# A change to a kernel

A Trainium2 kernel in Tile. Each change is traced through the code before it is run; then its result is given, and at the end why.

## The inputs

From the reference program:

~~~python
kernel_name = 'mk_decoder_preln_d1_seqx_r4_e43b97'
~~~

The reference program's inputs, by name, type and shape:

~~~text
x: float32 [16, 112, 512]
ctx_2048: float32 [16, 375, 512]
mask_BxS2_ik0: int32 [16, 375]
L0_attn_Wq: float32 [512, 512]
L0_attn_Wk: float32 [512, 512]
L0_attn_Wv: float32 [512, 512]
L0_attn_Wo: float32 [512, 512]
L0_attn_Wdown: float32 [32, 32]
L0_attn_Wup: float32 [32, 32]
L0_xattn_Wq: float32 [512, 512]
L0_xattn_bq: float32 [512]
L0_xattn_Wk: float32 [512, 512]
L0_xattn_bk: float32 [512]
L0_xattn_Wv: float32 [512, 512]
L0_xattn_bv: float32 [512]
L0_xattn_Wo: float32 [512, 512]
L0_xattn_bo: float32 [512]
L0_xattn_ln_gamma: float32 [512]
L0_xattn_ln_beta: float32 [512]
L0_xattn_residual_scale: float32 []
L0_ffn_W1: float32 [2048, 512]
L0_ffn_W2: float32 [512, 2048]
L0_ffn_W3: float32 [2048, 512]
~~~

## The kernel

This version passes the check below. Parts that the changes do not touch are left out, as marked.

~~~python
import math
from contextlib import ExitStack
import concourse.bass as bass
import concourse.tile as tile
from concourse import mybir
from concourse.bass import ds, ts
from concourse.masks import make_identity
from concourse._compat import with_exitstack
F32 = mybir.dt.float32
I32 = mybir.dt.int32
U8 = mybir.dt.uint8
AF = mybir.ActivationFunctionType
ALU = mybir.AluOpType
AX = mybir.AxisListType
P = 128
B, S, D = 16, 112, 512
S2 = 375
NT = B * S
TT = NT // P
C = D // P
H, DH = 16, 32
HG = 4
KC = 3
KP = S2 // KC
FF = 2048
FC = FF // P
GB = 4
GT = GB * S
NG = B // GB
EPS = 1e-5
LIM = 1e4
SCALE = 1.0 / math.sqrt(DH)
CLIP = 50.0 * math.sqrt(DH)
FB = 2 * P
# ... lines 35 to 62 left out
):
    nc = tc.nc
    keep = ctx.enter_context(tc.tile_pool(name="keep", bufs=1))
    ps = ctx.enter_context(tc.tile_pool(name="ps", bufs=2, space=bass.MemoryType.PSUM))
    def psum(tag, bufs, shape):
        return ps.tile(shape, F32, tag=tag, bufs=bufs, name=tag)
    ident = keep.tile([P, P], F32, name="ident")
    make_identity(nc, ident)
    eps_t = keep.tile([P, 1], F32, name="eps_t")
    nc.gpsimd.memset(eps_t, EPS)
    ones = keep.tile([P, DH], F32, name="ones")
    nc.gpsimd.memset(ones, 1.0)
    xr = keep.tile([P, TT, D], F32, name="xr")
    xyT = keep.tile([P, C, NT], F32, name="xyT")
# ... lines 77 to 79 left out
    lnp = both.enter_context(tc.tile_pool(name="lnp", bufs=2))
    def ln_stats(src, mv, k):
        st = lnp.tile([P, 6], F32, tag="st", name="st")
        nc.vector.bn_stats(st, src)
        nc.vector.bn_aggr(mv[:, k, :], st)
    def ln_rstd(mv, n):
        rstd = lnp.tile([P, TT], F32, tag="rstd", name="rstd")
        nc.scalar.activation(rstd[:, :n], mv[:, :n, 1], AF.Sqrt, bias=eps_t)
        nc.vector.reciprocal(rstd[:, :n], rstd[:, :n])
        return rstd
    def normalise(dst, src, mv, rstd, k):
        nc.vector.tensor_scalar(
            dst, src, mv[:, k, 0:1], rstd[:, k : k + 1], op0=ALU.subtract, op1=ALU.mult
        )
    def nan_clean(dst, src, fin):
        nc.gpsimd.tensor_scalar(dst, src, LIM, -LIM, op0=ALU.min, op1=ALU.max)
        nc.vector.tensor_scalar(fin, src, 0.0, 0.0, op0=ALU.mult, op1=ALU.is_equal)
        nc.vector.scalar_tensor_tensor(
            dst, in0=src, scalar=0.0, in1=dst, op0=ALU.max, op1=ALU.min
        )
        nc.vector.copy_predicated(dst, fin, src)
    def nan_clean_bounded(dst, src):
        nc.gpsimd.tensor_scalar(dst, src, LIM, -LIM, op0=ALU.min, op1=ALU.max)
        nc.vector.scalar_tensor_tensor(
            dst, in0=src, scalar=0.0, in1=dst, op0=ALU.max, op1=ALU.min
        )
    def to_features(src, t):
        tr = psum("mm", 2, [P, C, P])
        for c in range(C):
            nc.tensor.transpose(tr[:, c, :], src[:, ts(c, P)], ident)
        nc.scalar.copy(xyT[:, :, ts(t, P)], tr)
    def project_tokens(w, t):
        acc = psum("mm", 2, [P, D])
        for c in range(C):
            nc.tensor.matmul(
                acc, xyT[:, c, ts(t, P)], w[:, c, :], start=(c == 0), stop=(c == C - 1)
            )
        return acc
    def score_pair(rows):
        t = psum("sc", 2, [P, 2, 512])
        return t, t[:rows, :, : HG * S].rearrange("p i (j s) -> p i j s", j=HG)
    def weighted_values(y, sums, v, es, first, last):
        n = v.shape[0]
        for j in range(C):
# ... lines 124 to 136 left out
    def store_features(y, sums, b, scale):
        r = lnp.tile([P, C, S], F32, tag="r", name="r", bufs=1)
        nc.vector.reciprocal(r, sums)
        nc.vector.scalar_tensor_tensor(
            xyT[:, :, ts(b, S)], in0=y, scalar=scale, in1=r, op0=ALU.mult, op1=ALU.mult
        )
    def whole_tiles(g):
        return range((g * GT) // P, ((g + 1) * GT) // P)
    xw = both.enter_context(tc.tile_pool(name="xw", bufs=1))
    w_xq = xw.tile([P, C, D], F32, name="w_xq")
    w_xk = xw.tile([P, C, D], F32, name="w_xk")
    w_xv = xw.tile([P, C, D], F32, name="w_xv")
    w_xo = xw.tile([P, C, D], F32, name="w_xo")
    with ExitStack() as scope:
        sw = scope.enter_context(tc.tile_pool(name="sw", bufs=1))
        wq = sw.tile([P, C, D], F32, name="wq")
        wk = sw.tile([P, C, D], F32, name="wk")
        wv = sw.tile([P, C, D], F32, name="wv")
        wo = sw.tile([P, C, D], F32, name="wo")
        bd_down = sw.tile([P, P], F32, name="bd_down")
        bd_up = sw.tile([P, P], F32, name="bd_up")
# ... lines 158 to 162 left out
        with tc.tile_pool(name="raw", bufs=2) as raw:
            for src, dst in ((a_wq, wq), (a_wk, wk), (a_wv, wv), (a_wo_t, wo)):
                w = raw.tile([P, C, D], F32, tag="w", name="w")
# ... lines 166 to 182 left out
        qk = scope.enter_context(tc.tile_pool(name="qk", bufs=2))
        att = scope.enter_context(tc.tile_pool(name="att", bufs=4))
        mv1 = lnp.tile([P, TT, 2], F32, tag="mv", name="mv1")
# ... lines 186 to 188 left out
        for t in range(TT):
            xn = lnp.tile([P, D], F32, tag="xn", name="xn")
            normalise(xn, xr[:, t, :], mv1, rstd1, t)
            to_features(xn, t)
        for g in range(NG):
            qT = qk.tile([P, C, GT], F32, tag="qT", name="qT")
            kT = qk.tile([P, C, GT], F32, tag="kT", name="kT")
# ... lines 196 to 208 left out
            for bl in range(GB):
# ... lines 210 to 219 left out
                v = att.tile([S, H, DH], F32, tag="v", name="v", bufs=5)
                nc.scalar.copy(v.rearrange("p h r -> p (h r)"), acc[:S, :])
                vs.append(v)
            for bl in range(GB):
# ... lines 224 to 236 left out
                for _, sc in scs:
                    mx = att.tile([S, 2, HG], F32, tag="mx", name="mx")
                    nc.vector.tensor_reduce(mx, sc, AX.X, ALU.max)
                    e = att.tile([S, 2, HG, S], F32, tag="e", name="e", bufs=3)
# ... lines 241 to 244 left out
                    for i in range(2):
# ... lines 246 to 248 left out
                        eT = att.tile([S, HG, S], F32, tag="eT", name="eT", bufs=8)
# ... lines 250 to 256 left out
            mv = lnp.tile([P, TT, 2], F32, tag="mv", name="mv2")
# ... lines 258 to 262 left out
            for k, t in enumerate(tiles):
                xn = lnp.tile([P, D], F32, tag="xn", name="xn")
                normalise(xn, xr[:, t, :], mv, rstd, k)
                hs = lnp.tile([P, D], F32, tag="hs", name="hs")
                nan_clean_bounded(hs, xn)
                to_features(hs, t)
    with ExitStack() as scope:
        xc = scope.enter_context(tc.tile_pool(name="xc", bufs=1))
        xp = scope.enter_context(tc.tile_pool(name="xp", bufs=2))
        bq = xc.tile([P, C], F32, name="bq")
        bk = xc.tile([P, C], F32, name="bk")
        nc.scalar.dma_start(out=bq, in_=c_bq)
        nc.scalar.dma_start(out=bk, in_=c_bk)
        rows = {}
        for name, src in (("bv", c_bv), ("bo", c_bo), ("gamma", c_gamma), ("beta", c_beta)):
            rows[name] = xc.tile([P, D], F32, name=name)
            nc.scalar.dma_start(out=rows[name], in_=src.partition_broadcast(P))
        rs = xc.tile([P, 1], F32, name="rs")
        nc.scalar.dma_start(out=rs, in_=c_rs.partition_broadcast(P))
        nc.vector.tensor_scalar(rs, rs, 0.0, 0.3, op0=ALU.max, op1=ALU.min)
        mi = xc.tile([KP, B * KC], I32, name="mi")
        nc.scalar.dma_start(out=mi, in_=mask_t)
        hi = xc.tile([KP, B * KC], F32, name="hi")
        nc.vector.tensor_scalar(hi, mi, 0.5, 2.0 * CLIP, op0=ALU.is_gt, op1=ALU.mult)
        nc.vector.tensor_scalar(hi, hi, -CLIP, None, op0=ALU.add)
        zero = xc.tile([KP, B * KC], F32, name="zero")
        nc.vector.tensor_scalar(zero, hi, 0.0, None, op0=ALU.min)
        def queries(g):
            qT = xp.tile([P, C, GT], F32, tag="qT", name="qT")
            for j in range(C):
                acc = psum("mm", 2, [P, D])
                for c in range(C):
                    nc.tensor.matmul(
                        acc[:, :GT],
                        w_xq[:, c, ts(j, P)],
                        xyT[:, c, ts(g, GT)],
                        start=(c == 0),
                        stop=(c == C - 1),
                    )
                raw = xp.tile([P, GT], F32, tag="qraw", name="raw")
                nc.scalar.activation(raw, acc[:, :GT], AF.Identity, bias=bq[:, j : j + 1])
                fin = xp.tile([P, GT], U8, tag="qfin", name="fin")
                nan_clean(qT[:, j, :], raw, fin)
            return qT
        def keys_values(b):
            craw = xp.tile([P, C, S2], F32, tag="craw", name="craw", bufs=1)
            nc.sync.dma_start(out=craw, in_=ctx_t[b])
            cT = xp.tile([P, C, S2], F32, tag="cT", name="cT")
            for half in range(2):
                fin = xp.tile([P, 2, S2], U8, tag="cfin", name="fin")
                nan_clean(cT[:, ts(half, 2), :], craw[:, ts(half, 2), :], fin)
            kT = xp.tile([P, C, S2], F32, tag="kT", name="kT")
            for half in range(2):
                raw = xp.tile([P, 2, S2], F32, tag="kraw", name="raw")
# ... lines 317 to 330 left out
                fin = xp.tile([P, 2, S2], U8, tag="cfin", name="fin")
                nan_clean(kT[:, ts(half, 2), :], raw, fin)
            v = xp.tile([KP, KC, H, DH], F32, tag="v", name="v")
            for kc in range(KC):
# ... lines 335 to 343 left out
                raw = xp.tile([KP, H, DH], F32, tag="vraw", name="raw")
# ... lines 345 to 347 left out
                fin = xp.tile([KP, H, DH], U8, tag="vfin", name="fin")
                nan_clean(v[:, kc, :, :], raw, fin)
            return kT, v
        def attend(b, qT, kT, v):
# ... lines 352 to 354 left out
            for kc in range(KC):
# ... lines 356 to 368 left out
                for _, sc in scs:
                    e = xp.tile([KP, 2, HG, S], F32, tag="e", name="e", bufs=5)
# ... lines 371 to 383 left out
        for g in range(NG):
# ... lines 385 to 391 left out
            mvd = lnp.tile([P, TT, 2], F32, tag="mv", name="mvd")
            deltas = []
            for k, t in enumerate(tiles):
                acc = project_tokens(w_xo, t)
                raw = lnp.tile([P, D], F32, tag="xn", name="raw")
                nc.vector.tensor_tensor(raw, acc, rows["bo"], ALU.add)
                d = xp.tile([P, D], F32, tag="d", name="d", bufs=4)
                fin = lnp.tile([P, D], U8, tag="fin", name="fin")
# ... lines 400 to 404 left out
            mv = lnp.tile([P, TT, 2], F32, tag="mv", name="mv3")
# ... lines 406 to 408 left out
                nc.gpsimd.tensor_tensor(d, d, rows["gamma"], ALU.mult)
# ... lines 410 to 413 left out
            for k, t in enumerate(tiles):
                xn = lnp.tile([P, D], F32, tag="hs", name="xn")
# ... lines 416 to 418 left out
    fw = ctx.enter_context(tc.tile_pool(name="fw", bufs=1))
    w1 = fw.tile([P, C, FF], F32, name="w1")
    w3 = fw.tile([P, C, FF], F32, name="w3")
    w2 = fw.tile([P, FC, D], F32, name="w2")
# ... lines 423 to 428 left out
    hp = ctx.enter_context(tc.tile_pool(name="hp", bufs=2))
    with tc.tile_pool(name="had", bufs=2) as had:
        h_a = had.tile([P, P], F32, tag="h", name="h_a")
        nc.vector.tensor_copy(h_a, ident)
        n = 1
        while n < P:
            h_b = had.tile([P, P], F32, tag="h", name="h_b")
# ... lines 436 to 441 left out
        for c in range(FC):
            raw = had.tile([P, D], F32, tag="raw", name="raw")
# ... lines 444 to 448 left out
        while n < FC:
            for m in range(0, FC, 2 * n):
                for u in range(0, n, 2):
# ... lines 452 to 454 left out
                    diff = had.tile([P, 2, D], F32, tag="diff", name="diff")
# ... lines 456 to 459 left out
    for f in range(NT // FB):
        hT = hp.tile([P, FC, FB], F32, tag="hT", name="hT")
        for c in range(FC):
# ... lines 463 to 472 left out
            gate = hp.tile([P, FB], F32, tag="gate", name="gate")
            nc.scalar.activation(gate, up[:, 0, :FB], AF.Silu)
            nc.vector.tensor_tensor(hT[:, c, :], up[:, 1, :FB], gate, ALU.mult)
        for k in range(FB // P):
# ... lines 477 to 482 left out
            o = hp.tile([P, D], F32, tag="o", name="o")
            nc.vector.tensor_tensor(o, acc, xr[:, t, :], ALU.add)
            nc.sync.dma_start(out=out[ts(t, P), :], in_=o)
class Filler:
    def __init__(self):
        self.queue = []
        self.owed = 0.0
    def add(self, *pieces):
        self.queue.extend(pieces)
    def fill(self, us):
        self.owed += us
        while self.queue and self.owed > 0:
            took = next(self.queue[0], None)
            if took is None:
                self.queue.pop(0)
            else:
                self.owed -= took
    def drain(self):
        self.owed = 0.0
        self.fill(1e9)
        self.owed = 0.0
@with_exitstack
def finite_layer(
    ctx: ExitStack,
    tc: tile.TileContext,
# ... lines 508 to 511 left out
    a_wq: bass.AP,
    a_wk: bass.AP,
    a_wv: bass.AP,
    a_wo_t: bass.AP,
# ... lines 516 to 532 left out
):
    nc = tc.nc
    keep = ctx.enter_context(tc.tile_pool(name="keep", bufs=1))
    banks = ExitStack()
    ps = {"": banks.enter_context(tc.tile_pool(name="ps", bufs=2, space=bass.MemoryType.PSUM))}
    wt = ctx.enter_context(tc.tile_pool(name="wt", bufs=8))
    ln = ctx.enter_context(tc.tile_pool(name="ln", bufs=2))
    ev = ExitStack()
    bigp = ev.enter_context(tc.tile_pool(name="bigp", bufs=4))
    evp = ev.enter_context(tc.tile_pool(name="evp", bufs=4))
    def psum(tag, shape, bufs=2):
        return ps[""].tile(shape, F32, tag=tag, bufs=bufs, name=tag)
    def weight(name):
        return wt.tile([P, C, D], F32, tag="w", name=name)
    def big(name):
        return bigp.tile([P, C, GT], F32, tag="big", name=name)
    def pair(name, tag="e", bufs=3):
        return evp.tile([P, 2, HG, S], F32, tag=tag, name=name, bufs=bufs)
    def values(name):
        return evp.tile([P, H, DH], F32, tag="v", name=name, bufs=5)
    def row(name):
        return ln.tile([P, D], F32, tag="row", name=name, bufs=4)
    raws = [weight(n) for n in ("raw_q", "raw_k", "raw_v")]
    wq, wk, wv, wo = (weight(n) for n in ("wq", "wk", "wv", "wo"))
    xk = weight("xk")
    def load_weight(w, src):
        nc.sync.dma_start(out=w, in_=src.rearrange("(c p) n -> p c n", p=P))
    xr = keep.tile([P, TT, D], F32, name="xr")
    def load_x(tiles):
        n = len(tiles)
        nc.sync.dma_start(
            out=xr[:, tiles[0] : tiles[0] + n, :],
            in_=x[ds(tiles[0] * P, n * P), :].rearrange("(t p) n -> p t n", p=P),
        )
    read = [range(0, 4), range(4, 7), range(7, 11), range(11, 14)]
    whole = [range((g * GT) // P, ((g + 1) * GT) // P) for g in range(NG)]
    small = keep.tile([P, 2, DH], F32, name="small")
    nc.scalar.dma_start(out=small[:, 0, :], in_=a_down.unsqueeze(0).to_broadcast([HG, DH, DH]))
    nc.gpsimd.dma_start(out=small[:, 1, :], in_=a_up_t.unsqueeze(0).to_broadcast([HG, DH, DH]))
    load_x(read[0])
    load_weight(raws[0], a_wq)
    load_weight(raws[1], a_wk)
    load_weight(raws[2], a_wv)
    load_x(read[1])
    load_weight(wo, a_wo_t)
    load_x(read[2])
    load_x(read[3])
    load_weight(xk, c_wk_t)
    ident = keep.tile([P, P], F32, name="ident")
    make_identity(nc, ident)
    ones = keep.tile([P, P], F32, name="ones")
    nc.gpsimd.memset(ones, 1.0)
    bd = [keep.tile([P, P], F32, name=f"bd{k}") for k in range(2)]
    bdm = [keep.tile([P, P], F32, name=f"bdm{k}") for k in range(2)]
    for k in range(2):
        nc.gpsimd.memset(bd[k], 0.0)
        for i in range(HG):
            nc.scalar.copy(bd[k][ts(i, DH), ts(i, DH)], small[ts(i, DH), k, :])
    xyT = keep.tile([P, C, NT], F32, name="xyT")
    seen = keep.tile([P, 4 * TT * 2 + (B + B // 2) * C], F32, name="seen")
    mv = seen[:, : 4 * TT * 2].rearrange("p (l t s) -> p l t s", l=4, s=2)
    ssq = seen[:, 4 * TT * 2 :].rearrange("p (b j) -> p b j", j=C)
    bq = keep.tile([P, C], F32, name="bq")
    bk = keep.tile([P, C], F32, name="bk")
    bv = keep.tile([P, C], F32, name="bv")
    nc.gpsimd.dma_start(out=bq, in_=c_bq)
    nc.gpsimd.dma_start(out=bk, in_=c_bk)
    nc.gpsimd.dma_start(out=bv, in_=c_bv.rearrange("(c p) -> p c", p=P))
    rows = {}
    for name, src in (("bo", c_bo), ("gamma", c_gamma)):
        rows[name] = keep.tile([P, D], F32, name=name)
        nc.gpsimd.dma_start(out=rows[name], in_=src.partition_broadcast(P))
    rs = keep.tile([P, 1], F32, name="rs")
    nc.gpsimd.dma_start(out=rs, in_=c_rs.partition_broadcast(P))
    nc.gpsimd.tensor_scalar(rs, rs, 0.0, 0.3, op0=ALU.max, op1=ALU.min)
    rs2 = keep.tile([P, 1], F32, name="rs2")
    nc.gpsimd.tensor_tensor(rs2, rs, rs, ALU.mult)
    mi = keep.tile([KP, B * KC], I32, name="mi")
    nc.gpsimd.dma_start(out=mi, in_=mask_t)
    hi = keep.tile([KP, B * KC], F32, name="hi")
    nc.gpsimd.tensor_scalar(hi, mi, 0.5, 2.0 * CLIP, op0=ALU.is_gt, op1=ALU.mult)
    nc.gpsimd.tensor_scalar(hi, hi, -CLIP, None, op0=ALU.add)
    def stats(src, l, t):
        st = ln.tile([P, 6], F32, tag="st", name="st")
        nc.vector.bn_stats(st, src)
        nc.vector.bn_aggr(mv[:, l, t, :], st)
    def rstd_of(l, tiles, scale=1.0):
        n = len(tiles)
        t = ln.tile([P, 4, HG], F32, tag="rstd", name="rstd", bufs=4)
        v, u, y = (t[:, k, :n] for k in range(3))
        nc.vector.tensor_scalar(
            v, mv[:, l, tiles[0] : tiles[-1] + 1, 1], scale, EPS, op0=ALU.mult, op1=ALU.add
        )
        nc.vector.tensor_scalar(
            u.bitcast(I32), v.bitcast(I32), 1, None, op0=ALU.logical_shift_right
        )
        nc.vector.tensor_scalar(
            y.bitcast(I32), u.bitcast(I32), -1, 0x5F3759DF, op0=ALU.mult, op1=ALU.add
        )
        for _ in range(3):
            nc.vector.scalar_tensor_tensor(u, in0=y, scalar=-0.5, in1=y, op0=ALU.mult, op1=ALU.mult)
            nc.vector.tensor_tensor(u, u, v, ALU.mult)
            nc.vector.scalar_tensor_tensor(y, in0=u, scalar=1.5, in1=y, op0=ALU.add, op1=ALU.mult)
        return y
    def normalised(l, tiles, rstd, k):
        xn = row("xn")
        t = tiles[k]
        nc.vector.tensor_scalar(
            xn,
            xr[:, t, :],
            mv[:, l, t, 0:1],
            rstd[:, k : k + 1],
            op0=ALU.subtract,
            op1=ALU.mult,
        )
        return xn
    class Norm:
        def __init__(self, l, tiles):
            self.l, self.tiles = l, tiles
        def start(self, with_stats):
            if with_stats:
                for t in self.tiles:
                    stats(xr[:, t, :], self.l, t)
            self.rstd = rstd_of(self.l, self.tiles)
            self.xn = [
                normalised(self.l, self.tiles, self.rstd, k) for k in range(len(self.tiles))
            ]
        def begin(self):
            self.start(True)
            yield 0.0
        def transposes(self):
            for k, t in enumerate(self.tiles):
                tr = psum("mm", [P, C, P])
                for c in range(C):
                    nc.tensor.transpose(tr[:, c, :], self.xn[k][:, ts(c, P)], ident)
                nc.scalar.copy(xyT[:, :, ts(t, P)], tr)
                yield 0.5
            if self.l == 1:
                beta = row("beta")
                nc.gpsimd.dma_start(out=beta, in_=c_beta.partition_broadcast(P))
                for t in self.tiles:
                    nc.gpsimd.tensor_tensor(xr[:, t, :], xr[:, t, :], beta, ALU.add)
    def block_products(k):
        tr = psum("mm", [P, C, P])
        nc.tensor.transpose(tr[:, 0, :], bd[k], ident)
        nc.scalar.copy(bd[k], tr[:, 0, :])
        nc.tensor.matmul(tr[:, 1, :], bd[0], bd[k], start=True, stop=True)
        nc.scalar.copy(bdm[k], tr[:, 1, :])
        yield 0.5
    def fold(dst, src, block):
        for m in range(C):
            acc = psum("mm", [P, D])
            for j in range(C):
                if block is None:
                    nc.tensor.transpose(acc[:, ts(j, P)], src[:, j, ts(m, P)], ident)
                else:
                    nc.tensor.matmul(
                        acc[:, ts(j, P)], src[:, j, ts(m, P)], block, start=True, stop=True
                    )
            nc.scalar.copy(dst[:, m, :], acc)
            yield 0.9
    def features(dst, w, src, n, bias=None):
        for j in range(C):
            acc = psum("mm", [P, D])
            for c in range(C):
                nc.tensor.matmul(
                    acc[:, :n], w[:, c, ts(j, P)], src[:, c, :], start=(c == 0), stop=(c == C - 1)
                )
            if bias is None:
                nc.scalar.copy(dst[:, j, :n], acc[:, :n])
            else:
                nc.scalar.activation(
                    dst[:, j, :n], acc[:, :n], AF.Identity, bias=bias[:, j : j + 1]
                )
            yield n * 4 / 600.0
    def squares(src, n, k):
        for j in range(C):
            junk = ln.tile([P, GT], F32, tag="r", name="junk")
            nc.vector.tensor_tensor_reduce(
                junk[:, :n],
                src[:, j, :n],
                src[:, j, :n],
                1.0,
                0.0,
                ALU.mult,
                ALU.add,
                ssq[:, k, j : j + 1],
            )
    def token_rows(dst, w, src):
        n = src.shape[2]
        acc = psum("mm", [P, D])
        for c in range(C):
            nc.tensor.matmul(
                acc[:n, :], src[:, c, :], w[:, c, :], start=(c == 0), stop=(c == C - 1)
            )
        nc.scalar.copy(dst[:n].rearrange("p h r -> p (h r)"), acc[:n, :])
    def project(w, t):
        acc = psum("mm", [P, D])
        for c in range(C):
            nc.tensor.matmul(
                acc, xyT[:, c, ts(t, P)], w[:, c, :], start=(c == 0), stop=(c == C - 1)
            )
        return acc
    def scores(k_of, q_of, rows_):
        scs = [psum("sc", [P, 2, 512]) for _ in range(2)]
        views = [
            s[:rows_, :, : HG * S].rearrange("p i (j s) -> p i j s", j=HG) for s in scs
        ]
        for j in range(C):
            for i in range(HG):
                nc.tensor.matmul(
                    views[i // 2][:, i % 2, j, :], k_of(i, j), q_of(i, j), start=True, stop=True
                )
        return views
    def weighted_values(y, v, es, first, last):
        n = v.shape[0]
        for j in range(C):
            for i in range(HG):
                nc.tensor.matmul(
                    y[ts(i, DH), j, :],
                    v[:, HG * j + i, :],
                    es[i // 2][:n, i % 2, j, :],
                    start=first and j == 0,
                    stop=last,
                    skip_group_check=True,
                )
    def key_sums(sums, es, n):
        for i in range(HG):
            nc.tensor.matmul(
                sums[ts(i, DH), :, :], ones[:n, :DH], es[i // 2][:n, i % 2], start=True, stop=True
            )
    class Pending:
        def __init__(self):
            self.kept = None
        def put(self, *kept):
            self.kept = kept
        def store(self):
            if self.kept is None:
                return
            y, sums, b, scale = self.kept
            self.kept = None
            r = ln.tile([P, C, S], F32, tag="r", name="r")
            nc.vector.reciprocal(r, sums)
            nc.vector.scalar_tensor_tensor(
                xyT[:, :, ts(b, S)], in0=y, scalar=scale, in1=r, op0=ALU.mult, op1=ALU.mult
            )
    pending = Pending()
    class Group:
        def __init__(self, g):
            self.g, self.v = g, []
        def queries(self):
            self.q = big("qT")
            yield from features(self.q, wq, xyT[:, :, ts(self.g, GT)], GT)
        def keys(self):
            self.k = big("kT")
            yield from features(self.k, wk, xyT[:, :, ts(self.g, GT)], GT)
        def values(self, bls):
            for bl in bls:
                v = values("v")
                token_rows(v[:S], wv, xyT[:, :, ds(self.g * GT + bl * S, S)])
                self.v.append(v)
                yield 3.5
    def after_self(tiles, norm):
        for t in tiles:
            acc = project(wo, t)
            nc.vector.tensor_tensor(xr[:, t, :], acc, xr[:, t, :], ALU.add)
            stats(xr[:, t, :], norm.l, t)
            yield 3.5
        norm.start(False)
    def self_attention(b, grp, f, us):
        bl = b % GB
        scs = scores(
            lambda i, j: grp.q[ds(i * DH, DH), j, ts(bl, S)],
            lambda i, j: grp.k[ds(i * DH, DH), j, ts(bl, S)],
            S,
        )
        es = []
        for sc in scs:
            mx = ln.tile([S, 2, HG], F32, tag="mx", name="mx")
            nc.vector.reduce_max(mx, sc, axis=AX.X)
            e = pair("e", "es", 3)[:S]
            behind = nc.vector.tensor_tensor(
                e, sc, mx.unsqueeze(3).to_broadcast([S, 2, HG, S]), ALU.subtract
            )
            nc.scalar.activation(e, e, AF.Exp, scale=SCALE)
            es.append(e)
        with tc.issue_after(behind.ins):
            pending.store()
        f.fill(0.35 * us)
        eTs = []
        for e, share in zip(es, (0.2, 0.2)):
            tr = psum("sc", [P, 2, 512])
            trv = tr[:S, :, : HG * S].rearrange("p i (j s) -> p i j s", j=HG)
            for i in range(2):
                for j in range(C):
                    nc.tensor.transpose(trv[:, i, j, :], e[:, i, j, :], ident[:S, :S])
            eT = pair("eT")
            nc.scalar.copy(eT[:S], trv)
            eTs.append(eT)
            f.fill(share * us)
        y = psum("ys", [P, C, S])
        sums = psum("ys", [P, C, S])
        weighted_values(y, grp.v[bl][:S], eTs, True, True)
        key_sums(sums, eTs, S)
        pending.put(y, sums, b, 1.0)
        f.drain()
    class Keys:
        def __init__(self, b):
            self.b, self.v = b, []
            self.c = big("cT")
            nc.sync.dma_start(out=self.c[:, :, :S2], in_=ctx_t[b])
        def keys(self):
            self.k = big("kT")
            yield from features(self.k, xk, self.c[:, :, :S2], S2, bk)
            squares(self.k, S2, self.b)
        def values(self):
            for kc in range(KC):
                v = values("v")
                token_rows(v[:KP], xv, self.c[:, :, ts(kc, KP)])
                self.v.append(v)
                yield 3.5
    class Queries:
        def __init__(self, n):
            self.n = n
        def pieces(self):
            self.q = evp.tile([P, C, 2 * S], F32, tag="q", name="q", bufs=2)
            yield from features(self.q, xq, xyT[:, :, ts(self.n, 2 * S)], 2 * S, bq)
            squares(self.q, 2 * S, B + self.n)
    def output_bias():
        rep = row("rep")
        repv = rep.rearrange("p (c m) -> p c m", c=C)
        for c in range(C):
            nc.gpsimd.tensor_scalar(repv[:, c, :], ones, bv[:, c : c + 1], None, op0=ALU.mult)
        yield 0.0
        acc = psum("mm", [P, D])
        for c in range(C):
            nc.tensor.matmul(
                acc, repv[:, c, :], xo[:, c, :], start=(c == 0), stop=(c == C - 1)
            )
        nc.vector.tensor_tensor(rows["bo"], acc, rows["bo"], ALU.add)
        yield 3.5
    def after_cross(tiles, norm):
        ds_ = []
        for t in tiles:
            acc = project(xo, t)
            d = row("d")
            nc.vector.tensor_tensor(d, acc, rows["bo"], ALU.add)
            stats(d, 2, t)
            ds_.append(d)
            yield 3.5
        rstd = rstd_of(2, tiles, rs2)
        nc.vector.tensor_scalar(rstd, rstd, rs, None, op0=ALU.mult)
        for k, t in enumerate(tiles):
            d = ds_[k]
            nc.vector.scalar_tensor_tensor(
                d,
                in0=d,
                scalar=mv[:, 2, t, 0:1],
                in1=rows["gamma"],
                op0=ALU.subtract,
                op1=ALU.mult,
            )
            nc.vector.scalar_tensor_tensor(
                xr[:, t, :],
                in0=d,
                scalar=rstd[:, k : k + 1],
                in1=xr[:, t, :],
                op0=ALU.mult,
                op1=ALU.add,
            )
            stats(xr[:, t, :], norm.l, t)
        norm.start(False)
    class Cross:
        def __init__(self):
            self.late = None
        def step(self, b, kc, q, keys, f, us):
            scs = scores(
                lambda i, j: keys.k[ds(i * DH, DH), j, ts(kc, KP)],
                lambda i, j: q[ds(i * DH, DH), j, ts(b % 2, S)],
                KP,
            )
            n = b * KC + kc
            late = self.late
            es = []
            self.late = (b, kc, keys.v[kc][:KP], es)
            for i, sc in enumerate(scs):
                e = pair("es", "es", 3) if kc == 0 else pair("e")
                self.clip = nc.vector.tensor_scalar(
                    e[:KP], sc, -CLIP, hi[:, n : n + 1], op0=ALU.max, op1=ALU.min
                ).ins
                nc.scalar.activation(e[:KP], e[:KP], AF.Exp, scale=SCALE)
                es.append(e)
                if i == 0:
# ... lines 926 to 928 left out
            f.fill(us)
        def weigh(self, late):
            if late is None:
                return
            b, kc, v, es = late
            if kc == 0:
                self.y = psum("ys", [P, C, S])
                self.es = es
            weighted_values(self.y, v, es, kc == 0, kc == KC - 1)
        def add(self, late, i):
            if late is not None and late[1] > 0:
                total = self.es[i][:KP]
                nc.vector.tensor_tensor(total, total, late[3][i][:KP], ALU.add)
        def divide(self, late):
            if late is not None and late[1] == KC - 1:
                sums = psum("ys", [P, C, S])
                key_sums(sums, self.es, KP)
                pending.put(self.y, sums, late[0], 1.0 / (1.0 + 1e-8))
                pending.store()
    UNITS = FC // 2
    dram = ctx.enter_context(
        tc.tile_pool(name="dram", bufs=1, space=bass.MemoryType.DRAM)
    )
    blocks = [
        [dram.tile([P, 8, 2, P], F32, name=f"blocks{u}_{i}") for i in range(2)]
# ... lines 954 to 956 left out
    def block_tile(name):
        return weight(name).rearrange("p c (k m) -> p (c k m)", m=P).rearrange(
            "p (s k m) -> p s k m", s=8, k=2
        )
    def weight_sums(u):
        tiles = []
# ... lines 963 to 982 left out
    def load_blocks(u, i):
        o = block_tile("f")
        nc.sync.dma_start(out=o, in_=blocks[u][i])
        return o
    class Pass:
        def __init__(self, n):
            self.n = n
            self.b = [
                [xyT[:, ts(d, 2), ds((2 * n + k) * GT, GT)] for k in range(2)] for d in range(2)
            ]
# ... lines 993 to 1005 left out
        def start(self):
            self.h = fw.tile([P, FC, 2 * GT], F32, tag="hT", name="hT")
        def hidden(self, c, half):
            return self.h[:, c, ts(half, GT)]
        def products(self, u, i):
            o = load_blocks(u, i)
            (b11, b12), (b21, b22) = self.b
            if i == 0:
                bank_a, bank_b, bank_c, bank_d = (
                    psum("gate", [P, D], 4)[:, :GT] for _ in range(4)
                )
            else:
                bank_a, bank_b = (psum("mm", [P, D])[:, :GT] for _ in range(2))
                bank_c, bank_d = (psum("ys", [P, D])[:, :GT] for _ in range(2))
            def product(bank, s, t, first):
                for k in range(2):
                    nc.tensor.matmul(
                        bank,
                        o[:, s, k, :],
                        t[:, k, :],
                        start=first and k == 0,
                        stop=k == 1,
                        skip_group_check=True,
                    )
            def temp(name):
                return fw.tile([P, GT], F32, tag=name, name=name)
            add = nc.vector.tensor_tensor
            lo, hi_ = u, u + UNITS
            product(bank_a, 0, b11, True)
            u2 = temp(f"u2{i}")
            nc.scalar.copy(u2, bank_a)
            product(bank_b, 5, self.t2, True)
            add(u2, bank_b, u2, ALU.add)
            product(bank_c, 6, self.t3, True)
            u3 = temp(f"u3{i}")
            add(u3, bank_c, u2, ALU.add)
            product(bank_d, 4, self.t1, True)
            c22 = u3 if i == 0 else self.hidden(hi_, 1)
            add(c22, bank_d, u3, ALU.add)
            product(bank_a, 1, b21, False)
            product(bank_c, 3, self.t4, False)
            c21 = temp("c21") if i == 0 else self.hidden(hi_, 0)
            add(c21, bank_c, u2, ALU.add)
            product(bank_d, 7, b22, False)
            c12 = u2 if i == 0 else self.hidden(lo, 1)
            add(c12, bank_d, u2, ALU.add)
            if i == 0:
                c11 = temp("c11")
                nc.scalar.activation(c11, bank_a, AF.Silu)
                for c in (c22, c21, c12):
                    nc.scalar.activation(c, c, AF.Silu)
                self.gates = c11, c22, c21, c12
            else:
                c11, g22, g21, g12 = self.gates
                add(self.hidden(lo, 0), bank_a, c11, ALU.mult)
                for c, g in ((c22, g22), (c21, g21), (c12, g12)):
                    add(c, c, g, ALU.mult)
    pe = ctx.enter_context(tc.manual_schedule(engines={mybir.EngineType.PE}))
    f = Filler()
    n1 = [Norm(0, r) for r in read]
    n2 = [Norm(1, r) for r in whole]
    n3 = [Norm(3, r) for r in whole]
    grp = [Group(g) for g in range(NG)]
    n1[0].start(True)
    f.add(block_products(0), fold(wq, raws[0], bdm[0]), n1[0].transposes(), grp[0].queries())
    f.add(fold(wk, raws[1], None), grp[0].keys())
    f.add(block_products(1), fold(wv, raws[2], bdm[1]), grp[0].values(range(GB)))
    f.drain()
    xv = weight("xv")
    xq = weight("xq")
    xo = weight("xo")
    kv = []
    def lay(b, us, *pieces):
        f.add(*pieces)
        self_attention(b, grp[b // GB], f, us)
    n1[1].start(True)
    lay(0, 13, n1[1].transposes(), grp[1].queries())
    lay(1, 12, grp[1].keys())
    lay(2, 11, grp[1].values(range(2)))
    load_weight(xv, c_wv_t)
    load_weight(xq, c_wq_t)
    load_weight(xo, c_wo_t)
    n1[2].start(True)
    lay(3, 9, n1[2].transposes(), grp[1].values(range(2, GB)))
    lay(4, 10, after_self(whole[0], n2[0]))
    lay(5, 12, grp[2].queries())
    lay(6, 14, grp[2].keys(), n2[0].transposes())
    n1[3].start(True)
    lay(7, 16, n1[3].transposes(), grp[2].values(range(GB)))
    lay(8, 14, after_self(whole[1], n2[1]))
    lay(9, 12, grp[3].queries())
    lay(10, 14, grp[3].keys(), n2[1].transposes())
    lay(11, 14, grp[3].values(range(GB)))
    kv.append(Keys(0))
    lay(12, 14, after_self(whole[2], n2[2]), output_bias())
    lay(13, 12, kv[0].keys(), n2[2].transposes())
    lay(14, 11, kv[0].values())
    kv.append(Keys(1))
    qs = [Queries(n) for n in range(B // 2)]
    lay(15, 10, qs[0].pieces())
    pending.store()
    cross = Cross()
    n3w = None
    passes = [Pass(n) for n in range(2)]
    prepared = []
    for b in range(B):
        g, bl = divmod(b, GB)
        us = 0.0
        if b + 2 < B:
            kv.append(Keys(b + 2))
        if b + 1 < B:
            f.add(kv[b + 1].keys())
            us += 20.5
        if bl == 0:
            if g == 0:
                f.add(after_self(whole[3], n2[3]))
            elif g < 3:
                f.add(after_cross(whole[g - 1], n3[g - 1]))
            us += 13.0 if g < 3 else 0.0
        if bl == 2 and g < 3:
            f.add(n2[3].transposes() if g == 0 else n3[g - 1].transposes())
            us += 2.0
        if b + 1 < B:
            if b % 2:
                f.add(qs[(b + 1) // 2].pieces())
                us += 6.0
            f.add(kv[b + 1].values())
        if b == B - 1:
            f.add(after_cross(whole[2], n3[2]))
            us += 10.5
        if 1 <= b <= UNITS + 1:
            for sums in prepared[-1:]:
                next(sums)
            if b <= UNITS:
                prepared.append(weight_sums(b - 1))
                next(prepared[-1])
        if b == B - 1:
            passes[0].token_sums()
        for kc in range(KC):
            cross.step(b, kc, qs[b // 2].q, kv[b], f, us / KC)
        f.drain()
    cross.weigh(cross.late)
    cross.add(cross.late, 0)
    cross.add(cross.late, 1)
    cross.divide(cross.late)
    ev.close()
    banks.close()
    ps[""] = ctx.enter_context(
        tc.tile_pool(name="psf", bufs=2, space=bass.MemoryType.PSUM, reuse_waits="tile")
    )
    fw = ctx.enter_context(tc.tile_pool(name="fw", bufs=1, reuse_waits="tile"))
# ... lines 1157 to 1190 left out
    def output(p):
        chunks = [c for u in range(UNITS) for c in (u, u + UNITS)]
        per = 2 * GT // P
        for k in range(per):
            t = p.n * per + k
            acc = psum("mm", [P, D])
            for c in chunks:
# ... lines 1198 to 1203 left out
                )
            o = row("o")
            nc.vector.tensor_tensor(o, acc, xr[:, t, :], ALU.add)
            nc.sync.dma_start(out=out[ts(t, P), :], in_=o)
    had = hadamard()
    def run(*pieces):
        for p in pieces:
            for _ in p:
                pass
    p = passes[0]
    p.start()
    p.products(0, 0)
    run(n3[2].transposes(), after_cross(whole[3], n3[3]))
    p.products(0, 1)
    for u in range(1, UNITS):
        for i in range(2):
            if (u, i) == (1, 1):
                run(n3[3].transposes())
            elif u > 1:
                for _ in range(6):
                    next(had, None)
            p.products(u, i)
    for _ in had:
        pass
    good = ln.tile([P, seen.shape[1]], F32, tag="good", name="good", bufs=1)
    nc.vector.tensor_scalar(good, seen, 0.0, 0.0, op0=ALU.mult, op1=ALU.is_equal)
    count = ln.tile([P, 1], F32, tag="count", name="count", bufs=1)
    nc.vector.tensor_reduce(count, good, axis=AX.X, op=ALU.min)
    total = psum("ys", [P, C, S])
    nc.tensor.matmul(total[:1, 0, :1], count, ones[:, :1], start=True, stop=True)
    nc.vector.tensor_scalar(unfit, total[:1, 0, :1], P - 0.5, None, op0=ALU.is_lt)
    output(p)
    p = passes[1]
# ... lines 1237 to 1243 left out
def decoder_layer(ctx: ExitStack, tc: tile.TileContext, *args):
    nc = tc.nc
    flag = ctx.enter_context(tc.tile_pool(name="flag", bufs=1))
    unfit = flag.tile([1, 1], I32, name="unfit")
    finite_layer(tc, unfit, *args)
    with tc.If(nc.values_load(unfit, min_val=0, max_val=1, skip_runtime_bounds_check_because="a comparison gives 0 or 1") > 0):
        general_layer(tc, *args)
def kernel(**inputs):
# ... lines 1252 to 1282 left out
    for name, v in laid.items():
        v = np.ascontiguousarray(v)
        arrays[f"in_{name}"] = v
        args.append(
            nc.dram_tensor(
# ... lines 1288 to 1290 left out
    args.append(nc.dram_tensor("out_y", (NT, D), F32, kind="ExternalOutput").ap())
# ... lines 1292 to 1296 left out
~~~

## The check

Each version is built for the chip and then run in the instruction-level simulator with its race detector on. The run must end, and the outputs must be finite and agree with the reference within bounds. A version can fail by a data race, a semaphore race, a deadlock, NaN or inf, wrong values, a read of memory that it has not written, or a refusal by the build. The simulator fills memory that was never written with NaN and refuses most reads of bytes that still belong to an earlier tile. Tile gives a tile its slot at its first write; tiles of one tag take their slots in the order in which the code first writes them, while other ready work may be reordered; a deadlock over slots is found when the kernel is built.

## Change 1, to the kernel above

~~~diff
--- before.py
+++ after.py
@@ -1,3 +1,4 @@
+import itertools
 import math
 from contextlib import ExitStack
 import concourse.bass as bass
@@ -501,6 +502,13 @@
         self.owed = 0.0
         self.fill(1e9)
         self.owed = 0.0
+def mixed(a, b):
+    a, b = iter(a), iter(b)
+    while True:
+        took = [next(p, None) for p in (a, b)]
+        if took[0] is None and took[1] is None:
+            return
+        yield sum(t for t in took if t is not None)
 @with_exitstack
 def finite_layer(
     ctx: ExitStack,
@@ -570,8 +578,8 @@
     nc.scalar.dma_start(out=small[:, 0, :], in_=a_down.unsqueeze(0).to_broadcast([HG, DH, DH]))
     nc.gpsimd.dma_start(out=small[:, 1, :], in_=a_up_t.unsqueeze(0).to_broadcast([HG, DH, DH]))
     load_x(read[0])
+    load_weight(raws[1], a_wk)
     load_weight(raws[0], a_wq)
-    load_weight(raws[1], a_wk)
     load_weight(raws[2], a_wv)
     load_x(read[1])
     load_weight(wo, a_wo_t)
@@ -584,10 +592,18 @@
     nc.gpsimd.memset(ones, 1.0)
     bd = [keep.tile([P, P], F32, name=f"bd{k}") for k in range(2)]
     bdm = [keep.tile([P, P], F32, name=f"bdm{k}") for k in range(2)]
+    diag = ln.tile([P, (4 * TT * 2 + (B + B // 2) * C)], F32, tag="good", name="diag", bufs=1)
+    diag = diag[:, :P].rearrange("p (i d) -> p i d", i=HG)
+    nc.gpsimd.memset(diag, 0.0)
+    for i in range(HG):
+        nc.gpsimd.memset(diag[ts(i, DH), i, :], 1.0)
     for k in range(2):
-        nc.gpsimd.memset(bd[k], 0.0)
-        for i in range(HG):
-            nc.scalar.copy(bd[k][ts(i, DH), ts(i, DH)], small[ts(i, DH), k, :])
+        nc.vector.tensor_tensor(
+            bd[k].rearrange("p (i d) -> p i d", i=HG),
+            diag,
+            small[:, k, :].unsqueeze(1).to_broadcast([P, HG, DH]),
+            ALU.mult,
+        )
     xyT = keep.tile([P, C, NT], F32, name="xyT")
     seen = keep.tile([P, 4 * TT * 2 + (B + B // 2) * C], F32, name="seen")
     mv = seen[:, : 4 * TT * 2].rearrange("p (l t s) -> p l t s", l=4, s=2)
@@ -698,13 +714,15 @@
                 nc.tensor.matmul(
                     acc[:, :n], w[:, c, ts(j, P)], src[:, c, :], start=(c == 0), stop=(c == C - 1)
                 )
+                if c == 1:
+                    yield n * 2 / 600.0
             if bias is None:
                 nc.scalar.copy(dst[:, j, :n], acc[:, :n])
             else:
                 nc.scalar.activation(
                     dst[:, j, :n], acc[:, :n], AF.Identity, bias=bias[:, j : j + 1]
                 )
-            yield n * 4 / 600.0
+            yield n * 2 / 600.0
     def squares(src, n, k):
         for j in range(C):
             junk = ln.tile([P, GT], F32, tag="r", name="junk")
@@ -725,14 +743,20 @@
             nc.tensor.matmul(
                 acc[:n, :], src[:, c, :], w[:, c, :], start=(c == 0), stop=(c == C - 1)
             )
+            if c == 1:
+                yield 1.75
         nc.scalar.copy(dst[:n].rearrange("p h r -> p (h r)"), acc[:n, :])
-    def project(w, t):
+        yield 1.75
+    def project(w, t, into):
         acc = psum("mm", [P, D])
         for c in range(C):
             nc.tensor.matmul(
                 acc, xyT[:, c, ts(t, P)], w[:, c, :], start=(c == 0), stop=(c == C - 1)
             )
-        return acc
+            if c == 1:
+                yield 1.75
+        into(acc)
+        yield 1.75
     def scores(k_of, q_of, rows_):
         scs = [psum("sc", [P, 2, 512]) for _ in range(2)]
         views = [
@@ -789,15 +813,14 @@
         def values(self, bls):
             for bl in bls:
                 v = values("v")
-                token_rows(v[:S], wv, xyT[:, :, ds(self.g * GT + bl * S, S)])
                 self.v.append(v)
-                yield 3.5
+                yield from token_rows(v[:S], wv, xyT[:, :, ds(self.g * GT + bl * S, S)])
     def after_self(tiles, norm):
         for t in tiles:
-            acc = project(wo, t)
-            nc.vector.tensor_tensor(xr[:, t, :], acc, xr[:, t, :], ALU.add)
+            yield from project(
+                wo, t, lambda acc: nc.vector.tensor_tensor(xr[:, t, :], acc, xr[:, t, :], ALU.add)
+            )
             stats(xr[:, t, :], norm.l, t)
-            yield 3.5
         norm.start(False)
     def self_attention(b, grp, f, us):
         bl = b % GB
@@ -848,9 +871,8 @@
         def values(self):
             for kc in range(KC):
                 v = values("v")
-                token_rows(v[:KP], xv, self.c[:, :, ts(kc, KP)])
                 self.v.append(v)
-                yield 3.5
+                yield from token_rows(v[:KP], xv, self.c[:, :, ts(kc, KP)])
     class Queries:
         def __init__(self, n):
             self.n = n
@@ -871,37 +893,43 @@
             )
         nc.vector.tensor_tensor(rows["bo"], acc, rows["bo"], ALU.add)
         yield 3.5
-    def after_cross(tiles, norm):
-        ds_ = []
-        for t in tiles:
-            acc = project(xo, t)
-            d = row("d")
-            nc.vector.tensor_tensor(d, acc, rows["bo"], ALU.add)
-            stats(d, 2, t)
-            ds_.append(d)
-            yield 3.5
-        rstd = rstd_of(2, tiles, rs2)
-        nc.vector.tensor_scalar(rstd, rstd, rs, None, op0=ALU.mult)
-        for k, t in enumerate(tiles):
-            d = ds_[k]
-            nc.vector.scalar_tensor_tensor(
-                d,
-                in0=d,
-                scalar=mv[:, 2, t, 0:1],
-                in1=rows["gamma"],
-                op0=ALU.subtract,
-                op1=ALU.mult,
-            )
-            nc.vector.scalar_tensor_tensor(
-                xr[:, t, :],
-                in0=d,
-                scalar=rstd[:, k : k + 1],
-                in1=xr[:, t, :],
-                op0=ALU.mult,
-                op1=ALU.add,
-            )
-            stats(xr[:, t, :], norm.l, t)
-        norm.start(False)
+    class AfterCross:
+        def __init__(self, tiles, norm):
+            self.tiles, self.norm, self.d = tiles, norm, []
+        def projections(self):
+            for t in self.tiles:
+                d = row("d")
+                self.d.append(d)
+                yield from project(
+                    xo, t, lambda acc: nc.vector.tensor_tensor(d, acc, rows["bo"], ALU.add)
+                )
+                stats(d, 2, t)
+        def finish(self):
+            rstd = rstd_of(2, self.tiles, rs2)
+            nc.vector.tensor_scalar(rstd, rstd, rs, None, op0=ALU.mult)
+            for k, t in enumerate(self.tiles):
+                d = self.d[k]
+                nc.vector.scalar_tensor_tensor(
+                    d,
+                    in0=d,
+                    scalar=mv[:, 2, t, 0:1],
+                    in1=rows["gamma"],
+                    op0=ALU.subtract,
+                    op1=ALU.mult,
+                )
+                nc.vector.scalar_tensor_tensor(
+                    xr[:, t, :],
+                    in0=d,
+                    scalar=rstd[:, k : k + 1],
+                    in1=xr[:, t, :],
+                    op0=ALU.mult,
+                    op1=ALU.add,
+                )
+                stats(xr[:, t, :], self.norm.l, t)
+            self.norm.start(False)
+        def pieces(self):
+            yield from self.projections()
+            self.finish()
     class Cross:
         def __init__(self):
             self.late = None
@@ -1048,7 +1076,7 @@
             add(c21, bank_c, u2, ALU.add)
             product(bank_d, 7, b22, False)
             c12 = u2 if i == 0 else self.hidden(lo, 1)
-            add(c12, bank_d, u2, ALU.add)
+            self.last = add(c12, bank_d, u2, ALU.add).ins
             if i == 0:
                 c11 = temp("c11")
                 nc.scalar.activation(c11, bank_a, AF.Silu)
@@ -1066,10 +1094,16 @@
     n2 = [Norm(1, r) for r in whole]
     n3 = [Norm(3, r) for r in whole]
     grp = [Group(g) for g in range(NG)]
+    warm = psum("sc", [P, 2, 512])
+    for k in range(20):
+        nc.tensor.transpose(warm[:, 0, ts(k % HG, P)], ident, ident)
     n1[0].start(True)
-    f.add(block_products(0), fold(wq, raws[0], bdm[0]), n1[0].transposes(), grp[0].queries())
-    f.add(fold(wk, raws[1], None), grp[0].keys())
-    f.add(block_products(1), fold(wv, raws[2], bdm[1]), grp[0].values(range(GB)))
+    f.add(mixed(fold(wk, raws[1], None), block_products(0)))
+    f.add(mixed(fold(wq, raws[0], bdm[0]), n1[0].transposes()), grp[0].queries())
+    f.drain()
+    n1[1].start(True)
+    f.add(mixed(grp[0].keys(), block_products(1)))
+    f.add(mixed(fold(wv, raws[2], bdm[1]), n1[1].transposes()), grp[0].values(range(GB)))
     f.drain()
     xv = weight("xv")
     xq = weight("xq")
@@ -1078,31 +1112,30 @@
     def lay(b, us, *pieces):
         f.add(*pieces)
         self_attention(b, grp[b // GB], f, us)
-    n1[1].start(True)
-    lay(0, 13, n1[1].transposes(), grp[1].queries())
+    lay(0, 12, grp[1].queries())
     lay(1, 12, grp[1].keys())
-    lay(2, 11, grp[1].values(range(2)))
+    lay(2, 11, grp[1].values(range(3)))
     load_weight(xv, c_wv_t)
     load_weight(xq, c_wq_t)
     load_weight(xo, c_wo_t)
     n1[2].start(True)
-    lay(3, 9, n1[2].transposes(), grp[1].values(range(2, GB)))
-    lay(4, 10, after_self(whole[0], n2[0]))
+    lay(3, 7, mixed(grp[1].values(range(3, GB)), n1[2].transposes()))
+    lay(4, 10.5, after_self(whole[0], n2[0]))
     lay(5, 12, grp[2].queries())
-    lay(6, 14, grp[2].keys(), n2[0].transposes())
+    lay(6, 13.5, mixed(grp[2].keys(), n2[0].transposes()))
     n1[3].start(True)
-    lay(7, 16, n1[3].transposes(), grp[2].values(range(GB)))
+    lay(7, 15.5, mixed(grp[2].values(range(GB)), n1[3].transposes()))
     lay(8, 14, after_self(whole[1], n2[1]))
     lay(9, 12, grp[3].queries())
-    lay(10, 14, grp[3].keys(), n2[1].transposes())
+    lay(10, 14, mixed(grp[3].keys(), n2[1].transposes()))
     lay(11, 14, grp[3].values(range(GB)))
     kv.append(Keys(0))
-    lay(12, 14, after_self(whole[2], n2[2]), output_bias())
-    lay(13, 12, kv[0].keys(), n2[2].transposes())
-    lay(14, 11, kv[0].values())
+    lay(12, 14, output_bias(), after_self(whole[2], n2[2]))
+    lay(13, 11.5, mixed(kv[0].keys(), n2[2].transposes()))
+    lay(14, 10.5, kv[0].values())
     kv.append(Keys(1))
     qs = [Queries(n) for n in range(B // 2)]
-    lay(15, 10, qs[0].pieces())
+    lay(15, 6, qs[0].pieces())
     pending.store()
     cross = Cross()
     n3w = None
@@ -1120,18 +1153,20 @@
             if g == 0:
                 f.add(after_self(whole[3], n2[3]))
             elif g < 3:
-                f.add(after_cross(whole[g - 1], n3[g - 1]))
+                f.add(AfterCross(whole[g - 1], n3[g - 1]).pieces())
             us += 13.0 if g < 3 else 0.0
-        if bl == 2 and g < 3:
-            f.add(n2[3].transposes() if g == 0 else n3[g - 1].transposes())
-            us += 2.0
         if b + 1 < B:
             if b % 2:
                 f.add(qs[(b + 1) // 2].pieces())
                 us += 6.0
-            f.add(kv[b + 1].values())
+            if bl == 2 and g < 3:
+                f.add(mixed(kv[b + 1].values(), (n2[3] if g == 0 else n3[g - 1]).transposes()))
+                us += 2.0
+            else:
+                f.add(kv[b + 1].values())
         if b == B - 1:
-            f.add(after_cross(whole[2], n3[2]))
+            after = [AfterCross(whole[g], n3[g]) for g in (2, 3)]
+            f.add(after[0].projections())
             us += 10.5
         if 1 <= b <= UNITS + 1:
             for sums in prepared[-1:]:
@@ -1213,18 +1248,25 @@
     p = passes[0]
     p.start()
     p.products(0, 0)
-    run(n3[2].transposes(), after_cross(whole[3], n3[3]))
+    with tc.issue_after(p.last):
+        after[0].finish()
     p.products(0, 1)
+    def tiles_of(pieces):
+        for _ in pieces:
+            next(pieces, None)
+            yield
+    late = itertools.chain(
+        n3[2].transposes(), tiles_of(after[1].pieces()), itertools.repeat(None, 3),
+        n3[3].transposes(),
+    )
     for u in range(1, UNITS):
         for i in range(2):
-            if (u, i) == (1, 1):
-                run(n3[3].transposes())
-            elif u > 1:
-                for _ in range(6):
+            if u > 2:
+                for _ in range(6 + (u > 3)):
                     next(had, None)
+            next(late, None)
             p.products(u, i)
-    for _ in had:
-        pass
+    run(late, had)
     good = ln.tile([P, seen.shape[1]], F32, tag="good", name="good", bufs=1)
     nc.vector.tensor_scalar(good, seen, 0.0, 0.0, op0=ALU.mult, op1=ALU.is_equal)
     count = ln.tile([P, 1], F32, tag="count", name="count", bufs=1)
~~~

### Trace

1. The diff, hunk by hunk.
- `import itertools` and `mixed` are added: two generators are advanced in turn and the times summed.
- The DMAs of `raws[1]` and `raws[0]` swap (tag "w", 8 slots).
- `diag` (tag "good", one slot in `ln`, [128, 208]) is new; `bd[k]` becomes one VectorE product instead of a memset and four copies.
- `features`, `token_rows` and `project` yield in mid-accumulation, holding an "mm" bank.
- `after_cross` becomes `AfterCross`; `self.last` keeps an instruction.
- `warm` takes an "sc" tile. The start, the `lay` calls and the cross loop are reordered.
- The tail puts `finish` under `issue_after` and spreads `late` over `products`.

2. `diag` has 4·14·2 + 24·4 = 208 columns, as `good` does. The first memset covers columns 0..127, and the four block memsets start at partitions 0, 32, 64, 96. Is anything read that was not written? Only `diag[:, :P]` is read. Element (p, i, d) is one where p//32 = i, so `bd[p, 32i+d]` gets `small[p, k, d]`, the old diagonal blocks, with zeros elsewhere. Both SBUF inputs start at partition 0, so the Trainium skill's VectorE hang over inputs in different quadrants cannot arise. The later `good` writes all 208 columns before its reduce.

3. `warm`: 20 transposes go to `warm[:, 0, ts(k % HG, P)]`, columns 0..511 of one bank, and nothing reads them. "sc" already has two slots of two banks; with two "mm" and two "ys" banks the total stays 8. The next "sc" writer is also PE, which keeps program order here.

4. Start order. `mixed(fold(wk, raws[1], None), block_products(0))`: round one emits fold m=0 and the whole of `block_products(0)`; the next round finds that generator ended. So `bdm[0]` is written before `fold(wq, raws[0], bdm[0])`. Queries follow the four transposes that write tokens 0..511, and need 0..447. Keys of group 0 follow the wk fold, and `bdm[1]` comes before `fold(wv, ...)`. `n1[1]` (tiles 4..6) is finished before `grp[1].queries()`, which reads tokens 448..895, exactly up to tile 6.

5. Can open accumulations starve "mm" (two banks)? In `mixed(grp[2].keys(), n2[0].transposes())`, `acc` takes bank A with c=0,1; `tr` takes B and is copied out; c=2,3 finish A and the copy is written; the next `tr` takes B, which was copied out first. No more than one generator of any pair yields with a bank open; `fold`, `transposes` and `block_products` close theirs before yielding. When `fill` stops midway, the other code uses "sc" and "ys" only, and each `drain` finishes the queue.

6. Does an interleaved `start=True` clear an open sum? The Trainium skill's PSUM page says a first matmul clears the bits of its own 2 KiB bank only. Each "mm" tile is 128 × 512 floats, a bank to itself, so c=2,3 still accumulate.

7. "v" has 5 slots, and `grp[1].values(range(3))` now runs in `lay(2)`. Group 0's v0 and v1 were last read in self_attention 0 and 1. Held are v2 and v3, plus three new ones: 5. In `lay(3)` v2 is free, so v3 + 3 + 1 = 5. `lay(7)`: one left plus four. In the cross loop at b=2, `us` is 22.5 or more; the first fill covers about 7.5 or more of keys costing 10, or with other work ahead still does not reach the third value row, which needs kv[b].v0 freed in step 1.

8. Late-bound lambdas: `into(acc)` runs inside the `yield from` of its own iteration, so `t` and `d` are still current. `stats` now comes after the second yield; the following `next` emits it, and `drain`, or in the tail the following `next(late, None)`, reaches that.

9. Removed `bl == 2` block: b=2, 6, 10 have b+1 < 16 and take the mixed branch, so `n2[3]`, `n3[0]`, `n3[1]` transposes all remain. The beta addition after the last yield runs because `mixed` calls `next` until both end. `output_bias` moved ahead of `after_self` needs one "row" slot, freed by its matmuls.

10. Tail. `after[0].projections()` leaves three `d` rows, drained before `banks.close()`; `ln` stays open. `finish` sits behind `p.last`, a VectorE add of `products(0, 0)`. Does anything ahead of `p.last` need `finish`? PE reaches that product before `n3[2].transposes()`, which are the first users of its `xn`. So there is no cycle in the printed lines.

11. Count of `late`: 3 + 4 + 3 + 4 = 14 yields, against 7 units × 2 = 14 calls. `tiles_of` takes both yields of `project`, so each bank closes before `products`. At (2,1), (3,0), (3,1), (4,0) come tiles 10..13; at (4,1) the generator ends and runs `finish`; transposes fall at (6,0) to (7,1). They write tokens 1280..1791, while pass 0 reads 0..895. `n3[2].transposes()` writes 896..1279, disjoint from tile 10 that `after[1]` reads. `run(late, had)` ends all before `good` reads `seen`.

12. Rows in the tail: three `xn` leave by (2,0), then four `d`, then four `xn` after the last `d` reader. `xo` keeps a "w" slot until (4,0). Do the block loads then wait on it? Slots come from the free pool, and each `o` is freed by its own products, so seven others circulate.

13. `hadamard`, `weight_sums`, `token_sums` and part of `step` are left out. Whether `hadamard` takes "row" or "w" slots while four `d` rows are held cannot be read here.

14. Weighing: every suspicion closed on printed lines. The riskiest new access is an "mm" bank left open across other PE work, closed by one bank per tile and complete pieces on the other side of `mixed`. The residual risk is a slot deadlock through the unseen `hadamard`. The forecast is that the version will pass.

Verdict before the run: it passes the check (chance of passing: 82 in 100).

### Result

The version passed the check. It also gave the right result on a Trainium2 chip.

## Why change 1 passed

A near version deadlocked:

~~~text
DeadlockException: Deadlock detected!
Tile f_6381 (needed by I-6382, InstDMACopy from kernel.py::1013) is waiting for a slot of tag 'w' of pool 'wt' (bufs=8); all of that tag's slots are held by f_6176, f_6218, f_6313, t_5781, t_5782, w2_6359, w2_6373, xo_445.
Tile mm_6179 (needed by I-6186, InstMatmult from kernel.py::1050) is waiting for a slot of tag 'mm' (without tag= or offset=, a tile's tag is its name) of pool 'psf' (bufs=2); all of that tag's slots are held by mm_6173, mm_6178.
If the tiles on a line above must be live at the same time, raise bufs= for their tag or give some of them another tag.
  line 1330, in kernel: with tile.TileContext(nc) as tc:
~~~

From that version to this one:

~~~diff
--- before.py
+++ after.py
@@ -1252,6 +1252,11 @@
         after[0].finish()
     p.products(0, 1)
+    def tiles_of(pieces):
+        for _ in pieces:
+            next(pieces, None)
+            yield
     late = itertools.chain(
-        n3[2].transposes(), after[1].pieces(), itertools.repeat(None, 6), n3[3].transposes()
+        n3[2].transposes(), tiles_of(after[1].pieces()), itertools.repeat(None, 3),
+        n3[3].transposes(),
     )
     for u in range(1, UNITS):
@@ -1260,6 +1265,5 @@
                 for _ in range(6 + (u > 3)):
                     next(had, None)
-            for _ in range(4 if u == 1 else 2):
-                next(late, None)
+            next(late, None)
             p.products(u, i)
     run(late, had)
~~~

The riskiest place is the tail. `project` now stops with `yield 1.75` after `c == 1`, its "mm" bank still open, and `products` with `i == 1` takes both "mm" slots through `bank_a, bank_b = (psum("mm", [P, D])[:, :GT] for _ in range(2))`. PE runs under `manual_schedule`, so an accumulator whose last matmuls are written after `products` cannot close before it.

This version wraps `after[1].pieces()` in `tiles_of`, whose inner `next(pieces, None)` takes the second yield as well. Each `next(late, None)` therefore runs a whole tile: four matmuls and `into(acc)`. Both slots can then come free before `products`.

The near version stepped the raw generator four times per call at u = 1. Before (1,0) it ran three transposes and half of tile 10. Before (1,1) it finished tile 10, ran tile 11, and stopped half-way through tile 12. Its message fits: `mm_6179` waits while `mm_6173` and `mm_6178` hold the tag. These are likely bank_b, the open accumulator and bank_a. The "w" line is likely a consequence, since `xo_445` is held until the projections end.

The rule comes from code and message together: two slots, fixed PE order, and no release until the bank's last use.

The trace in hindsight. The forecast was right. Step 11 decided it: "`tiles_of` takes both yields of `project`, so each bank closes before `products`" is exactly what the near version lacked, and step 14 ranked the open bank as the main risk. Recounted, the 14 yields, the 14 calls and the places of tiles 10 to 13 all hold.

One count did not hold, in step 12.

Step 12's "seven others circulate" is too many for the block loads. The near message shows `t_5781`, `t_5782`, `w2_6359` and `w2_6373` in tag "w" beside the block loads, and the lines that make them are left out. Steps 13 and 14 left open a slot deadlock through `hadamard`; the build and the passing run settle that for this version. The chip's right result is reported separately from the simulator pass.

To carry over. When a generator is made to yield in mid-accumulation, count, at each place that steps it, whether its PSUM slot is closed before the next code on the same fixed-order engine that needs every slot of that tag.
